# A change to a kernel

A Trainium2 kernel in raw Bass. Each change is traced through the code before it is run; then its result is given, and at the end why.

## The kernel

This version passes the check below. Parts that the changes do not touch are left out, as marked.

~~~python
from contextlib import ExitStack
import numpy as np
import concourse.bass as bass
from concourse import mybir
ALU = mybir.AluOpType
ACT = mybir.ActivationFunctionType
F32 = mybir.dt.float32
F32R = mybir.dt.float32r
BF16 = mybir.dt.bfloat16
I32 = mybir.dt.int32
U32 = mybir.dt.uint32
U8 = mybir.dt.uint8
AX_X = mybir.AxisListType.X
P = 128
HEADS = 16
HEAD_DIM = 32
# ... lines 17 to 25 left out
def at_least(engine, semaphore, value):
    if not isinstance(value, int) or value > 0:
        engine.wait_ge(semaphore, value)
def split_products(nc, out, pairs, first=True, last=True):
    instruction = None
    for n, (lh, ll, rh, rl) in enumerate(pairs):
        for k, (left, right) in enumerate(((lh, rh), (lh, rl), (ll, rh))):
            instruction = nc.tensor.matmul(out, left, right, start=(first and n == 0 and k == 0),
                                           stop=(last and n == len(pairs) - 1 and k == 2))
    return instruction
def stage_attend(nc, T, keep):
    B, S, D = T["x"].shape
    C = D // P
    ST = S // P
    assert (D, S, HEADS * HEAD_DIM) == (512, 256, 512) and B >= 4
    JOBS, _, W = T["w_experts"].shape
    HALF = W // 2
    assert JOBS == HEADS + SHARED_PARTS
    scale = float(HEAD_DIM) ** -0.5
    with ExitStack() as ctx:
        def sb(name, shape, dt=F32):
            return ctx.enter_context(nc.sbuf_tensor(name, shape, dt))
        def sem(name):
            return ctx.enter_context(nc.semaphore(name))
        wk, wq, wv, wo = (sb(n, [P, 2, C, D], F32R) for n in ("wk", "wq", "wv", "wo"))
        wg = sb("wg", [P, C, 16])
        ident = sb("ident", [P, P])
        ones = sb("ones", [P, HEAD_DIM])
        minus_half = sb("minus_half", [P, ST])
        nbias = sb("nbias_all", [P, 1])
        x_in = sb("x_in", [P, ST, D])
        x_res = sb("x_res", [P, ST, D])
        ctx_in = sb("ctx_in", [P, C, S])
        ctx_t = sb("ctx_t", [P, 2, C, S], F32R)
        mask = sb("mask_t", [P, B, ST, S], U8)
        bound = sb("bound", [P, ST, S])
        stats = sb("stats", [P, 2, ST, 6])
        mean_var = sb("mean_var", [P, 2, ST, 2])
        var_eps = sb("var_eps", [P, 2, ST])
        rstd = sb("rstd", [P, 2, ST])
        spacer = sb("spacer", [P, 2])
# ... lines 67 to 74 stand in the diff
        rec = sb("rec", [P, S])
        o_all = sb("o_all", [P, C, S])
        o_t = sb("o_t", [P, 2, C, S], F32R)
        x1 = sb("x1", [P, ST, D])
        xn2 = sb("xn2", [P, ST, D])
        xn2_t = sb("xn2_t", [P, C, S])
        part = sb("expert_part", [P, HALF])
        part_high = sb("expert_part_high", [P, HALF], F32R)
        part_low = sb("expert_part_low", [P, HALF], F32R)
        psum = ctx.enter_context(nc.psum_tensor("attend_banks", [P, 3, 512], F32))
        sc = ctx.enter_context(nc.psum_tensor("attend_scores", [P, ST, 4 * S], F32))
        av = ctx.enter_context(nc.psum_tensor("attend_av", [P, 2, S], F32))
        w_loaded = [sem(f"w_loaded{n}") for n in range(4)]
        consts_loaded = sem("consts_loaded")
        x_loaded, ctx_loaded, mask_loaded, res_loaded, part_loaded = (
            sem(n) for n in ("x_loaded", "ctx_loaded", "mask_loaded", "res_loaded", "part_loaded"))
        xn2_kept, base_stored, xn2t_stored, part_stored = (
            sem(n) for n in ("xn2_kept", "base_stored", "xn2t_stored", "part_stored"))
        zeroed, ident_ready, q_zeroed, consts_made = (
            sem(n) for n in ("zeroed", "ident_ready", "q_zeroed", "consts_made"))
# ... lines 95 to 108 stand in the diff
        tokens = T["x"].rearrange("b (t p) d -> b p t d", p=P)
        base_dram = T["base"].rearrange("b (t p) d -> b p t d", p=P)
        xn2_dram = T["xn2"].rearrange("b (t p) d -> b p t d", p=P)
        parts = T["w_experts"].rearrange("e p (h w) -> e h p w", h=2)
        parts_high = T["w_high"].bitcast(F32).rearrange("e p (h w) -> e h p w", h=2)
        parts_low = T["w_low"].bitcast(F32).rearrange("e p (h w) -> e h p w", h=2)
        def halves(i):
            own = [(i, 0), (i, 1)]
            if isinstance(i, int) and i < 2:
                return own + [(HEADS, i)]
            if isinstance(i, int) and i == B - 1:
                return own + [(HEADS + 1, 0), (HEADS + 1, 1)]
            return own
        def nth_half(i):
            if isinstance(i, int) and i < 2:
                return 3 * i
            return 2 * i + (4 if isinstance(i, int) and i >= B else 2)
        def pick(ap, i, *more):
            if isinstance(i, int):
                return ap[(i, *more)]
            axes = {3: "a p s -> (a p) s", 4: "a p t s -> (a p) t s"}
            ap = ap[(bass.ds(i, 1), *more)]
            return ap.rearrange(axes[len(ap.shape)])
        block = ctx.enter_context(nc.Block())
        @block.sync
        def _(sp):
            def load(dst, src, free, count, loaded):
                at_least(sp, free, count)
                sp.dma_start(dst, src).then_inc(loaded, 16)
            def load_part(e, h, nth):
                load(part[:], pick(parts, e, h), part_low_ready, nth, part_loaded)
            def store_part(e, h, nth):
                at_least(sp, part_high_ready, nth + 1)
                sp.dma_start(pick(parts_high, e, h), part_high[:].bitcast(F32)).then_inc(part_stored, 16)
                at_least(sp, part_low_ready, nth + 1)
                sp.dma_start(pick(parts_low, e, h), part_low[:].bitcast(F32)).then_inc(part_stored, 16)
            def store(dst, src, ready, count, stored):
                at_least(sp, ready, count)
                sp.dma_start(dst, src).then_inc(stored, 16)
            def back_stores(j, i):
                store(pick(base_dram, j), x1[:], x1_ready, ST * (j + 1), base_stored)
                if i is not None:
                    load(x_res[:], pick(tokens, i), x1_ready, ST * i, res_loaded)
                store(pick(xn2_dram, j), xn2[:], xn2_ready, ST * (j + 1), xn2_kept)
                store(pick(T["xn2_t"], j), xn2_t[:], xn2t_ready, ST * (j + 1), xn2t_stored)
            staged = [probs[:, n, :, :, :].rearrange("p t h s -> p (t h s)").rearrange("p (c d) -> p c d", c=C)
                      for n in range(2)]
            load(ctx_in[:], pick(T["ctx_t"], 0), ctx_low, 0, ctx_loaded)
            load(staged[0], T["wk"], w_low, 0, w_loaded[0])
            load(x_in[:], pick(tokens, 0), xn_ready, 0, x_loaded)
            load(staged[1], T["wq"], w_low, 0, w_loaded[1])
            sp.dma_start(wg[:], T["wg"]).then_inc(consts_loaded, 16)
            sp.dma_start(nbias[:], T["nbias"].rearrange("(a b) -> a b", a=1).to_broadcast([P, 1])).then_inc(consts_loaded, 16)
            load(staged[0], T["wv"], w_low, 1, w_loaded[2])
            load(staged[1], T["wo"], w_low, 2, w_loaded[3])
            sp.dma_start(mask[:], T["mask_t"].rearrange("b p t s -> p b t s")).then_inc(mask_loaded, 16)
            load(x_in[:], pick(tokens, 1), xn_ready, ST, x_loaded)
            load(ctx_in[:], pick(T["ctx_t"], 1), ctx_low, 1, ctx_loaded)
            load(x_res[:], pick(tokens, 0), x1_ready, 0, res_loaded)
            load_part(0, 0, 0)
            def body(i, back=True, ahead2=True, more=True):
                split = [(*half, nth_half(i) + n) for n, half in enumerate(halves(i))]
                if ahead2:
                    load(x_in[:], pick(tokens, i + 2), xn_ready, ST * (i + 2), x_loaded)
                    load(ctx_in[:], pick(T["ctx_t"], i + 2), ctx_low, i + 2, ctx_loaded)
                store_part(*split[0])
                load_part(*split[1])
                if back:
                    back_stores(i - 1, i)
                store_part(*split[1])
                for half in split[2:]:
                    load_part(*half)
                    store_part(*half)
                if more:
                    load_part(i + 1, 0, split[-1][2] + 1)
            body(0, back=False)
            body(1)
            with sp.Fori(2, B - 2) as i:
# ... lines 187 to 194 left out
            sp.wait_ge(xn2_kept, 16 * B)
            sp.wait_ge(base_stored, 16 * B)
            sp.wait_ge(xn2t_stored, 16 * B)
            sp.wait_ge(part_stored, 64 * JOBS)
        @block.gpsimd
        def _(pool):
            nc.gpsimd.memset(ident[:], 0.0).then_inc(zeroed, 1)
            nc.gpsimd.memset(minus_half[:], -0.5).then_inc(consts_made, 1)
            nc.gpsimd.memset(ones[:], 1.0).then_inc(consts_made, 1)
            nc.gpsimd.memset(eps[:], LN_EPS).then_inc(consts_made, 1)
            pool.wait_ge(zeroed, 1)
            nc.gpsimd.affine_select(out=ident[:], in_=ident[:], compare_op=ALU.not_equal, fill=1.0, base=0,
                                    pattern=[[-1, P]], channel_multiplier=1).then_inc(ident_ready, 1)
            nc.gpsimd.memset(q_diag[:], 0.0).then_inc(q_zeroed, 1)
            pool.wait_ge(consts_made, 3)
            def inverse_std(which, n, var, eps_ready, done):
                at_least(pool, var, ST * (n + 1))
                nc.gpsimd.tensor_tensor(var_eps[:, which, :], mean_var[:, which, :, 1], eps[:],
                                        ALU.add).then_inc(eps_ready, 1)
                at_least(pool, eps_ready, n + 1)
                nc.gpsimd.tensor_tensor(rstd[:, which, :], var_eps[:, which, :], minus_half[:], ALU.pow).then_inc(done, 1)
            def context_low(n):
                at_least(pool, ctx_high, n + 1)
                nc.gpsimd.tensor_tensor(ctx_t[:, 1, :, :], ctx_in[:], ctx_t[:, 0, :, :].bitcast(F32),
                                        ALU.subtract).then_inc(ctx_low, 1)
            def expert_low(nth):
                at_least(pool, part_high_ready, nth + 1)
                at_least(pool, part_stored, 32 * nth)
                nc.gpsimd.tensor_tensor(part_low[:], part[:], part_high[:].bitcast(F32),
                                        ALU.subtract).then_inc(part_low_ready, 1)
            def output_low(i, c):
                at_least(pool, o_high, 4 * i + c + 1)
                nc.gpsimd.tensor_tensor(o_t[:, 1, c, :], o_all[:, c, :], o_t[:, 0, c, :].bitcast(F32),
                                        ALU.subtract).then_inc(o_low, 1)
            def body(i, back=True, next1=True, next2=True):
                if next1:
                    context_low(i + 1)
                expert_low(nth_half(i))
                if back:
                    inverse_std(1, i - 1, var2, eps2, rstd2)
                output_low(i, 0)
# ... lines 236 to 256 left out
        def _(pe):
            def transposes(n, t):
# ... lines 259 to 263 left out
                for c in range(C):
                    last = nc.tensor.transpose(psum[:, bank, c * P:(c + 1) * P], xn[:, t, c * P:(c + 1) * P], ident[:])
                last.then_inc(xn_turned, 1)
            def project(out, w, source, u):
                for cc in range(2):
                    channels = slice((2 * u + cc) * P, (2 * u + cc + 1) * P)
                    last = split_products(nc, out[:, cc * S:(cc + 1) * S],
# ... lines 271 to 273 left out
            def q_unit(n, u):
# ... lines 275 to 278 left out
                project(psum[:, (2, 0)[u], :], wq, xn_t, u).then_inc(q_done, 1)
            def k_unit(n, u):
                at_least(pe, w_low, 1)
                at_least(pe, ctx_low, n + 1)
                if u == 0:
                    at_least(pe, k_ready, 2 * n)
                    at_least(pe, x1_ready, ST * (n - 1))
                else:
                    at_least(pe, k_ready, 2 * n + 1)
                    at_least(pe, xn2t_ready, ST * (n - 1))
                project(psum[:, 1, :], wk, ctx_t, u).then_inc(k_done, 1)
            def v_unit(n, t):
                at_least(pe, w_low, 3)
                if t == 0:
                    at_least(pe, q_ready, 2 * n + 1)
                    at_least(pe, gate_ready, n - 1)
                else:
                    at_least(pe, q_ready, 2 * n + 2)
                tile = slice(t * P, (t + 1) * P)
                split_products(nc, psum[:, 2 - 2 * t, :],
                               [(ctx_t[:, 0, c, tile], ctx_t[:, 1, c, tile], wv[:, 0, c, :], wv[:, 1, c, :])
                                for c in range(C)]).then_inc(v_done, 1)
            def scores(i, c):
# ... lines 302 to 311 stand in the diff
                at_least(pe, v_ready, ST * (i + 1))
                at_least(pe, o_ready, 4 * i + c)
                for what in range(2):
                    for st in range(ST):
                        for j in range(4):
                            h = 4 * c + j
                            left = ones[:] if what else v_nat[:, st, h * HEAD_DIM:(h + 1) * HEAD_DIM]
                            last = nc.tensor.matmul(av[32 * j:32 * j + 32, what, :], left, probs[:, c % 2, st, j, :],
                                                    start=(st == 0), stop=(st == ST - 1), tile_position=(0, 32 * j),
                                                    skip_group_check=True)
                last.then_inc(av_ready, 1)
            def o_unit(j, t):
                at_least(pe, o_low, 4 * (j + 1))
                at_least(pe, xn2t_ready, ST * j)
                if t == 0:
                    if isinstance(j, int) and j == B - 1:
                        at_least(pe, v_ready, ST * B)
                    else:
                        at_least(pe, v_ready, ST * (j + 2))
                    bank = 0
                else:
                    if isinstance(j, int) and j == B - 1:
# ... lines 334 to 338 left out
                split_products(nc, psum[:, bank, :],
                               [(o_t[:, 0, c, tile], o_t[:, 1, c, tile], wo[:, 0, c, :], wo[:, 1, c, :])
                                for c in range(C)]).then_inc(o_done, 1)
            def xn2t_unit(j, t, more):
# ... lines 343 to 348 left out
                for c in range(C):
                    last = nc.tensor.transpose(psum[:, t, c * P:(c + 1) * P], xn2[:, t, c * P:(c + 1) * P], ident[:])
                last.then_inc(xn2_turned, 1)
            def gate_unit(j, more):
# ... lines 353 to 356 left out
                for t in range(ST):
                    for c in range(C):
                        last = nc.tensor.matmul(psum[:, 2, 16 * t:16 * t + 16], xn2_t[:, c, t * P:(t + 1) * P], wg[:, c, :],
                                                start=(c == 0), stop=(c == C - 1))
                last.then_inc(gate_done, 1)
# ... lines 362 to 402 left out
            pe.wait_ge(consts_loaded, 16 * 2)
            pe.wait_ge(consts_made, 3)
            pe.wait_ge(q_zeroed, 1)
            pe.wait_ge(w_low, 4)
# ... lines 407 to 418 left out
        def _(act):
            copy = nc.scalar.copy
            def context_high(n):
                at_least(act, ctx_loaded, 16 * (n + 1))
                at_least(act, v_done, ST * n)
                copy(ctx_t[:, 0, :, :], ctx_in[:]).then_inc(ctx_high, 1)
            def tokens_high(n, t):
                at_least(act, xn_turned, ST * n + t + 1)
# ... lines 427 to 444 stand in the diff
                copy(v_nat[:, t, :], psum[:, 2 - 2 * t, :]).then_inc(v_ready, 1)
            def xn2t_out(j, t):
                at_least(act, xn2_turned, ST * j + t + 1)
                at_least(act, xn2t_stored, 16 * j)
                at_least(act, gate_done, j)
                copy(xn2_t[:, :, t * P:(t + 1) * P], psum[:, t, :].rearrange("p (c s) -> p c s", c=C)).then_inc(xn2t_ready, 1)
            def gate_out(j):
                at_least(act, gate_done, j + 1)
                copy(keep["logits"][:, bass.ds(j * ST, ST), :],
                     psum[:, 2, 0:16 * ST].rearrange("p (t e) -> p t e", t=ST)).then_inc(gate_ready, 1)
            def output_high(i, c):
                at_least(act, o_ready, 4 * i + c + 1)
                if c == 0:
                    at_least(act, o_done, ST * i)
                copy(o_t[:, 0, c, :], o_all[:, c, :]).then_inc(o_high, 1)
            def expert_high(nth):
                at_least(act, part_loaded, 16 * (nth + 1))
                at_least(act, part_stored, 32 * nth)
# ... lines 463 to 493 stand in the diff
            staged = [probs[:, n, :, :, :].rearrange("p t h s -> p (t h s)").rearrange("p (c d) -> p c d", c=C)
                      for n in range(2)]
            def weight_high(n):
                act.wait_ge(w_loaded[n], 16)
                copy((wk, wq, wv, wo)[n][:, 0, :, :], staged[n % 2]).then_inc(w_high, 1)
# ... lines 499 to 515 stand in the diff
                body(i)
            body(B - 1, more=False)
            xn2t_out(B - 1, 0)
            xn2t_out(B - 1, 1)
            gate_out(B - 1)
            for nth in range(nth_half(B), nth_half(HEADS)):
                expert_high(nth)
        @block.vector
        def _(dve):
# ... lines 525 to 531 left out
            def normalise(dst, src, which, n, rstd_done, done):
                at_least(dve, rstd_done, n + 1)
                for t in range(ST):
                    nc.vector.tensor_scalar(dst[:, t, :], src[:, t, :], mean_var[:, which, t, 0:1], rstd[:, which, t:t + 1],
                                            ALU.subtract, ALU.mult).then_inc(done, 1)
# ... lines 537 to 543 left out
            def tokens_low(n, t):
                at_least(dve, xn_high, ST * n + t + 1)
                tile = slice(t * P, (t + 1) * P)
                nc.vector.tensor_tensor(xn_t[:, 1, :, tile], psum[:, 2 - 2 * t, :].rearrange("p (c s) -> p c s", c=C),
                                        xn_t[:, 0, :, tile].bitcast(F32), ALU.subtract).then_inc(xn_low, 1)
            def residual(j):
                at_least(dve, res_loaded, 16 * (j + 1))
                at_least(dve, base_stored, 16 * j)
                for t in range(ST):
                    at_least(dve, o_done, ST * j + t + 1)
                    nc.vector.tensor_tensor(x1[:, t, :], psum[:, t, :], x_res[:, t, :], ALU.add).then_inc(x1_ready, 1)
                at_least(dve, x1_ready, ST * (j + 1))
                moments(x1, 1, j, stats2, var2)
            def normalise2(j):
# ... lines 558 to 582 stand in the diff
                at_least(dve, den_ready, 4 * i + c + 1)
                nc.vector.reciprocal(rec[:], den[:]).then_inc(rec_ready, 1)
                at_least(dve, rec_ready, 4 * i + c + 1)
# ... lines 586 to 611 stand in the diff
                      for n in range(2)]
            def weight_low(n):
                w = (wk, wq, wv, wo)[n]
                dve.wait_ge(w_high, n + 1)
                nc.vector.tensor_tensor(w[:, 1, :, :], staged[n % 2], w[:, 0, :, :].bitcast(F32),
                                        ALU.subtract).then_inc(w_low, 1)
            weight_low(0)
# ... lines 619 to 634 stand in the diff
                body(i)
            body(B - 2, more2=False)
            body(B - 1, more=False, more2=False)
            residual(B - 1)
            normalise2(B - 1)
class SharedExpertSteps:
    pass
def shared_expert(nc, T, ctx, w, name, first, count, store_sums):
    _, P_, C, S = T["xn2_t"].shape
    D, ST = C * P, S // P
    assert count % 2 == 0 and SHARED_PARTS * T["w_high"].shape[2] == 3 * C * D
    def sb(part, shape, dt=F32):
        return ctx.enter_context(nc.sbuf_tensor(f"{name}_{part}", shape, dt))
    def sem(part):
        return ctx.enter_context(nc.semaphore(f"{name}_{part}"))
    x = sb("tokens", [P, C, S])
    x_t = sb("tokens_split", [P, 2, 2, C, S], F32R)
    silu_g = sb("silu", [P, 2, 2, S])
    h_t = sb("hidden", [P, 2, C, S], F32R)
    total = sb("base", [P, 1 if store_sums else count, ST, D])
    up_ps = ctx.enter_context(nc.psum_tensor(f"{name}_up_ps", [P, 2, 2, 2, S], F32))
    down_ps = ctx.enter_context(nc.psum_tensor(f"{name}_down_ps", [P, ST, D], F32))
    x_loaded, base_loaded, base_stored = (sem(n) for n in ("x_loaded", "base_loaded", "base_stored"))
    up_done, down_done, x_high, x_low, silu_ready, hidden, h_high, h_low, summed = (
        sem(n) for n in ("up_done", "down_done", "x_high", "x_low", "silu_ready", "hidden_ready", "h_high", "h_low",
                         "summed"))
    base = T["base"].rearrange("b (t p) d -> b p t d", p=P)
# ... lines 662 to 686 left out
    def up(pe, n, buffer, half):
        for which in range(2):
# ... lines 689 to 693 left out
            for cc in range(2):
                channels = slice((2 * half + cc) * P, (2 * half + cc + 1) * P)
                last = split_products(nc, up_ps[:, half, which, cc, :],
                                      [(w[:, 0, which, c, channels], w[:, 1, which, c, channels],
                                        x_t[:, buffer, 0, c, :], x_t[:, buffer, 1, c, :]) for c in range(C)])
            last.then_inc(up_done, 1)
    def down(pe, n):
        at_least(pe, h_low, 2 * (n + 1))
        at_least(pe, summed, ST * n)
        for t in range(ST):
            tile = slice(t * P, (t + 1) * P)
            split_products(nc, down_ps[:, t, :], [(h_t[:, 0, c, tile], h_t[:, 1, c, tile], w[:, 0, 2, c, :], w[:, 1, 2, c, :])
                                                  for c in range(C)]).then_inc(down_done, 1)
# ... lines 707 to 713 left out
    def tokens_high(act, n, buffer):
        at_least(act, x_loaded, 16 * (n + 1))
        at_least(act, up_done, 4 * (n - 1))
        nc.scalar.copy(x_t[:, buffer, 0, :, :], x[:]).then_inc(x_high, 1)
    def silu(act, n, half):
        at_least(act, up_done, 4 * n + 2 * half + 1)
        at_least(act, h_low, 2 * (n - 1) + half + 1)
        nc.scalar.activation(silu_g[:, half, :, :], up_ps[:, half, 0, :, :], ACT.Silu).then_inc(silu_ready, 1)
    def hidden_high(act, n, half):
        at_least(act, hidden, 2 * n + half + 1)
        at_least(act, down_done, ST * n)
        nc.scalar.copy(h_t[:, 0, 2 * half:2 * half + 2, :], silu_g[:, half, :, :]).then_inc(h_high, 1)
    def scalar(act):
        def step(n, buffer, more=True):
# ... lines 728 to 742 left out
    def tokens_low(dve, n):
        at_least(dve, x_high, n + 1)
        nc.vector.tensor_tensor(x_t[:, n % 2, 1, :, :], x[:], x_t[:, n % 2, 0, :, :].bitcast(F32),
                                ALU.subtract).then_inc(x_low, 1)
    def hide(dve, n, half):
        at_least(dve, silu_ready, 2 * n + half + 1)
        at_least(dve, up_done, 4 * n + 2 * half + 2)
        nc.vector.tensor_tensor(silu_g[:, half, :, :], up_ps[:, half, 1, :, :], silu_g[:, half, :, :],
                                ALU.mult).then_inc(hidden, 1)
    def hidden_low(dve, n, half):
        at_least(dve, h_high, 2 * n + half + 1)
        nc.vector.tensor_tensor(h_t[:, 1, 2 * half:2 * half + 2, :], silu_g[:, half, :, :],
                                h_t[:, 0, 2 * half:2 * half + 2, :].bitcast(F32), ALU.subtract).then_inc(h_low, 1)
    def add_base(dve, n):
        at_least(dve, base_loaded, 16 * (n + 1))
        for t in range(ST):
            at_least(dve, down_done, ST * n + t + 1)
            nc.vector.tensor_tensor(sums(n)[:, t, :], down_ps[:, t, :], sums(n)[:, t, :], ALU.add).then_inc(summed, 1)
# ... lines 761 to 784 left out
def stage_route(nc, T, keep, plan, shared_w, batches):
# ... lines 786 to 791 left out
    with ExitStack() as ctx:
        def sb(name, shape, dt=F32):
            return ctx.enter_context(nc.sbuf_tensor(name, shape, dt))
        def sem(name):
            return ctx.enter_context(nc.semaphore(name))
# ... lines 797 to 845 left out
        scores_ready, step, made, counted, places_ready, places_split, lane_hot_ready, block_hot_ready, pairs_summed = (
            sem(n) for n in ("sigmoid_ready", "dve_step", "route_consts", "counted", "places_ready", "places_split",
                             "lane_hot_ready", "block_hot_ready", "pairs_summed"))
        shared_w_loaded = sem("shared_w_loaded")
        chosen_ready, constants_zeroed = sem("chosen_ready"), sem("constants_zeroed")
        block = ctx.enter_context(nc.Block())
        @block.sync
        def _(sp):
# ... lines 854 to 856 left out
            sp.wait_ge(shared.base_stored, 16 * shared.count)
        @block.scalar
        def _(act):
            nc.scalar.activation(scores[:], keep["logits"][:], ACT.Sigmoid).then_inc(scores_ready, 1)
# ... lines 861 to 906 left out
        def _(dve):
# ... lines 908 to 914 left out
            dve.wait_ge(scores_ready, 1)
# ... lines 916 to 925 left out
            def ranks(values, out, work, n, between=lambda: None):
                for e in range(n):
# ... lines 928 to 930 left out
                    last = v.memset(work[:, :, e, e:e + 1], 0.0)
                    if e < n - 1:
                        last = v.tensor_tensor(work[:, :, e, e + 1:n], values[:, :, e + 1:n],
# ... lines 934 to 989 left out
            v.tensor_scalar(block_of[:], block_of[:], 1.0 / P, None, ALU.mult).then_inc(places_split, 1)
# ... lines 991 to 995 left out
            def block_hots(start, end):
                for n in range(start, end):
                    k, t = n // NT, n % NT
                    at_least(dve, pairs_summed, n - RING + 1)
                    v.scalar_tensor_tensor(out=block_hot[:, n % RING, :, :],
# ... lines 1001 to 1003 left out
                                           op0=ALU.is_equal, op1=ALU.mult).then_inc(block_hot_ready, 1)
# ... lines 1005 to 1047 left out
def stage_experts(nc, T, keep, plan):
    BLOCKS = keep["blocks"]
    D, C, F = 512, 4, 256
# ... lines 1051 to 1054 left out
    with ExitStack() as ctx:
        def sb(name, shape, dt=F32):
            return ctx.enter_context(nc.sbuf_tensor(name, shape, dt))
        def sem(name):
            return ctx.enter_context(nc.semaphore(name))
# ... lines 1060 to 1067 left out
        rows_ps = ctx.enter_context(nc.psum_tensor("rows_ps", [P, 2, D], F32))
        up_ps = ctx.enter_context(nc.psum_tensor("up_ps", [P, 2, 2 * F], F32))
        hid_ps = ctx.enter_context(nc.psum_tensor("hid_ps", [P, 2, 512], F32))
        down_ps = ctx.enter_context(nc.psum_tensor("down_ps", [P, 2, D], F32))
        zeroed, ident_ready = sem("zeroed2"), sem("ident_ready2")
        weights_loaded = [sem(f"weights_loaded{turn}") for turn in range(TURNS)]
        rows_loaded = [sem(f"rows_loaded{turn}") for turn in range(4)]
        stored = [sem(f"result_stored{turn}") for turn in range(4)]
        turned, up_ready, hidden_turned, down_ready = (
            sem(n) for n in ("rows_turned", "up_ready", "hidden_turned", "down_ready"))
        rows_high, rows_ready, silu_ready, hidden_ready, hid_high, hid_ready, result_ready = (
            sem(n) for n in ("rows_high", "rows_ready", "silu2_ready", "hidden_ready", "hid_high", "hid_ready",
# ... lines 1080 to 1118 left out
        def _(sp):
            def store(b, turn):
                dst = sorted_y[bass.ds(b, 1)].rearrange("a p d -> (a p) d") if not isinstance(b, int) else sorted_y[b]
                sp.wait_ge(result_ready, b + 1)
                sp.dma_start(dst, result[:, turn, :]).then_inc(stored[turn], 16)
# ... lines 1124 to 1128 left out
            for turn in range(4):
                sp.wait_ge(stored[turn], 16 * (BLOCKS // 4))
        @block.tensor
        def _(pe):
            def turn_rows(b, turn, nth):
# ... lines 1134 to 1136 left out
                for c in range(C):
                    last = nc.tensor.transpose(rows_ps[:, s, c * P:(c + 1) * P], rows[:, turn, c * P:(c + 1) * P], ident[:])
                last.then_inc(turned, 1)
            def up(b, turn, nth, half):
# ... lines 1141 to 1147 left out
                last = split_products(nc, up_ps[:, s, :],
# ... lines 1149 to 1152 left out
                if half == 1:
                    last.then_inc(up_ready, 1)
            def turn_hidden(b, s):
                pe.wait_ge(hidden_ready, b + 1)
                at_least(pe, hid_ready, b - 1)
                for c in range(FC):
                    last = nc.tensor.transpose(hid_ps[:, s, c * P:(c + 1) * P], hidden[:, s, c * P:(c + 1) * P], ident[:])
                last.then_inc(hidden_turned, 1)
# ... lines 1161 to 1192 left out
        def _(act):
            def rows_out(b, s):
                act.wait_ge(turned, b + 1)
                at_least(act, up_ready, b - 1)
                nc.scalar.copy(rows_t[:, s, 0, :], rows_ps[:, s, :]).then_inc(rows_high, 1)
            def hidden_out(b, s):
                act.wait_ge(hidden_turned, b + 1)
                at_least(act, down_ready, b - 1)
                nc.scalar.copy(hidden_t[:, s, 0, :], hid_ps[:, s, 0:F]).then_inc(hid_high, 1)
# ... lines 1202 to 1221 left out
        def _(dve):
            def rows_low(b, s):
                dve.wait_ge(rows_high, b + 1)
                nc.vector.tensor_tensor(rows_t[:, s, 1, :], rows_ps[:, s, :], rows_t[:, s, 0, :].bitcast(F32),
                                        ALU.subtract).then_inc(rows_ready, 1)
            def hide(b, s):
                dve.wait_ge(silu_ready, b + 1)
                at_least(dve, hidden_turned, b - 1)
                nc.vector.tensor_tensor(hidden[:, s, :], up_ps[:, s, F:2 * F], silu_g[:, s, :], ALU.mult).then_inc(hidden_ready, 1)
            def hidden_low(b, s):
                dve.wait_ge(hid_high, b + 1)
                nc.vector.tensor_tensor(hidden_t[:, s, 1, :], hid_ps[:, s, 0:F], hidden_t[:, s, 0, :].bitcast(F32),
                                        ALU.subtract).then_inc(hid_ready, 1)
# ... lines 1235 to 1259 left out
def stage_combine(nc, T, keep, plan, shared_w, batches):
    NT = keep["tiles"]
    D = 512
    with ExitStack() as ctx:
        def sb(name, shape, dt=F32):
            return ctx.enter_context(nc.sbuf_tensor(name, shape, dt))
        def sem(name):
            return ctx.enter_context(nc.semaphore(name))
# ... lines 1268 to 1271 left out
        gathered = [sem(f"gathered{s}") for s in range(DEPTH)]
        base_loaded = [sem(f"base_loaded{s}") for s in range(DEPTH)]
        out_stored = [sem(f"out_stored{s}") for s in range(DEPTH)]
        last_stored = sem("last_stored")
        added = sem("added")
        B, S, _ = T["x"].shape
        first = B - batches
        shared = shared_expert(nc, T, ctx, shared_w, "shared_last", first, batches, store_sums=False)
        ST = S // P
# ... lines 1281 to 1289 left out
        base = T["base"].rearrange("b (t p) d -> (b t) p d", p=P)
# ... lines 1291 to 1303 left out
        def _(sp):
            def load_base(t):
                at_least(sp, out_stored[t % DEPTH], 16 * (t // DEPTH))
                sp.dma_start(total[:, t % DEPTH, :], base[t]).then_inc(base_loaded[t % DEPTH], 16)
# ... lines 1308 to 1310 left out
            for t in range(NT):
                for step in shared_steps(t):
                    shared.transfers(sp, step)
                sp.wait_ge(added, TOP_K * (t + 1))
                sp.dma_start(out[t], sum_of(t)).then_inc(out_stored[t % DEPTH] if t < stored_tiles else last_stored, 16)
                if t + LOOK < stored_tiles:
                    load_base(t + LOOK)
            for s in range(DEPTH):
                sp.wait_ge(out_stored[s], 16 * len(range(s, stored_tiles, DEPTH)))
            sp.wait_ge(last_stored, 16 * (NT - stored_tiles))
# ... lines 1321 to 1333 left out
        def _(dve):
            for t in range(NT):
# ... lines 1336 to 1343 left out
                for k in range(TOP_K):
                    at_least(dve, added, TOP_K * t + k)
                    nc.vector.scalar_tensor_tensor(out=sum_of(t), in0=picked[:, s, k, :],
                                                   scalar=plan["weight"][:, k, t:t + 1], in1=sum_of(t),
                                                   op0=ALU.mult, op1=ALU.add).then_inc(added, 1)
def program(nc, T):
    B, S, D = T["x"].shape
    NT = B * S // P
    BLOCKS = NT * TOP_K + HEADS
    last = 2 * (4 * B // 16)
    T = dict(T)
    T["xn2"] = nc.dram_tensor("xn2_rows", [B, S, D], F32).ap()
    T["xn2_t"] = nc.dram_tensor("xn2_columns", [B, P, D // P, S], F32).ap()
    T["w_high"] = nc.dram_tensor("weights_high", T["w_experts"].shape, F32R).ap()
    T["w_low"] = nc.dram_tensor("weights_low", T["w_experts"].shape, F32R).ap()
    T["base"] = nc.dram_tensor("base_rows", [B, S, D], F32).ap()
    T["sorted_y"] = nc.dram_tensor("sorted_y", [BLOCKS * P, D], F32).ap()
# ... lines 1361 to 1365 left out
    ):
        plan = {"place": place, "weight": weight, "table": table, "token": token}
        keep = {"tiles": NT, "blocks": BLOCKS}
        with nc.sbuf_tensor("logits_all", [P, NT, HEADS], F32) as logits, ExitStack() as ctx:
# ... lines 1370 to 1375 left out
def lay_out(inputs):
    x = np.ascontiguousarray(inputs["x"])
    B, S, D = x.shape
# ... lines 1379 to 1402 left out
def kernel(**inputs):
# ... lines 1404 to 1407 left out
    T = {name[3:]: nc.dram_tensor(name, a.shape, mybir.dt.from_np(a.dtype), kind="ExternalInput").ap()
         for name, a in arrays.items()}
    T["out"] = nc.dram_tensor("out_rows", inputs["x"].shape, F32, kind="ExternalOutput").ap()
# ... lines 1411 to 1413 left out
~~~

## The check

Each version is built for the chip and then run in the instruction-level simulator with its race detector on. The run must end, and the outputs must be finite and agree with the reference within bounds. A version can fail by a data race, a semaphore race, a deadlock, NaN or inf, wrong values, a read of memory that it has not written, or a refusal by the build. The simulator fills memory that was never written with NaN and refuses most reads of bytes that still belong to an earlier tile.

## Change 1, to the kernel above

~~~diff
--- before.py
+++ after.py
@@ -67,8 +67,8 @@
         eps = sb("eps", [P, ST])
         xn = sb("xn", [P, ST, D])
         xn_t = sb("xn_t", [P, 2, C, S], F32R)
-        q_diag = sb("q_diag", [P, C, 4, S])
-        k_t = sb("k_t", [P, C, S])
+        q_diag = sb("q_diag", [P, 2, C, 4, S], F32R)
+        k_t = sb("k_t", [P, 2, C, S], F32R)
         v_nat = sb("v_nat", [P, ST, D])
         probs = sb("probs", [P, 2, ST, 4, S])
         den = sb("den", [P, S])
@@ -95,14 +95,15 @@
         xn_turned, q_done, k_done, v_done, o_done, xn2_turned, gate_done, scores_ready, av_ready = (
             sem(n) for n in ("xn_turned", "q_done", "k_done", "v_done", "o_done", "xn2_turned", "gate_done",
                              "scores_ready", "av_ready"))
-        w_high, ctx_high, xn_high, q_ready, k_ready, v_ready, xn2t_ready, gate_ready, o_high, part_high_ready = (
-            sem(n) for n in ("w_high", "ctx_high", "xn_high", "q_ready", "k_ready", "v_ready", "xn2t_ready",
+        w_high, ctx_high, xn_high, q_high, k_high, v_ready, xn2t_ready, gate_ready, o_high, part_high_ready = (
+            sem(n) for n in ("w_high", "ctx_high", "xn_high", "q_high", "k_high", "v_ready", "xn2t_ready",
                              "gate_ready", "o_high", "part_high_ready"))
+        positive, probs_ready = sem("positive"), sem("probs_ready")
         w_low, xn_low, stats1, var1, xn_ready, stats2, var2, xn2_ready, x1_ready, bound_ready = (
             sem(n) for n in ("w_low", "xn_low", "stats1", "var1", "xn_ready", "stats2", "var2", "xn2_ready",
                              "x1_ready", "bound_ready"))
-        clipped, probs_ready, den_ready, rec_ready, o_ready = (
-            sem(n) for n in ("clipped", "probs_ready", "den_ready", "rec_ready", "o_ready"))
+        q_ready, k_ready, masked, den_ready, rec_ready, o_ready = (
+            sem(n) for n in ("q_ready", "k_ready", "masked", "den_ready", "rec_ready", "o_ready"))
         eps1, rstd1, eps2, rstd2, ctx_low, o_low, part_low_ready = (
             sem(n) for n in ("eps1", "rstd1", "eps2", "rstd2", "ctx_low", "o_low",
                              "part_low_ready"))
@@ -302,10 +303,12 @@
                 at_least(pe, q_ready, 2 * i + c // 2 + 1)
                 at_least(pe, k_ready, 2 * i + c // 2 + 1)
                 for st in range(ST):
-                    at_least(pe, clipped, 8 * i + 2 * (c - 1) + st + 1)
+                    at_least(pe, positive, 8 * i + 2 * (c - 1) + st + 1)
                     for half in range(2):
-                        last = nc.tensor.matmul(sc[:, st, half * 512:(half + 1) * 512], k_t[:, c, st * P:(st + 1) * P],
-                                                q_diag[:, c, 2 * half:2 * half + 2, :], start=True, stop=True)
+                        tile, heads = slice(st * P, (st + 1) * P), slice(2 * half, 2 * half + 2)
+                        last = split_products(nc, sc[:, st, half * 512:(half + 1) * 512],
+                                              [(k_t[:, 0, c, tile], k_t[:, 1, c, tile],
+                                                q_diag[:, 0, c, heads, :], q_diag[:, 1, c, heads, :])])
                     last.then_inc(scores_ready, 1)
             def attend(i, c):
                 at_least(pe, probs_ready, 8 * i + 2 * c + 2)
@@ -427,18 +430,29 @@
                 at_least(act, q_done, 2 * n)
                 copy(xn_t[:, 0, :, t * P:(t + 1) * P],
                      psum[:, 2 - 2 * t, :].rearrange("p (c s) -> p c s", c=C)).then_inc(xn_high, 1)
-            def q_out(n, u):
+            def queries_high(n, u):
                 at_least(act, q_done, 2 * n + u + 1)
                 at_least(act, scores_ready, 8 * (n - 1) + 4 * (u + 1))
                 for h in range(4):
                     part = slice(32 * h, 32 * h + 32)
-                    last = nc.scalar.mul(q_diag[part, 2 * u:2 * u + 2, h, :],
-                                         psum[part, (2, 0)[u], :].rearrange("p (c s) -> p c s", c=2), scale)
-                last.then_inc(q_ready, 1)
-            def k_out(n, u):
+                    last = copy(q_diag[part, 0, 2 * u:2 * u + 2, h, :],
+                                psum[part, (2, 0)[u], :].rearrange("p (c s) -> p c s", c=2))
+                last.then_inc(q_high, 1)
+            def keys_high(n, u):
                 at_least(act, k_done, 2 * n + u + 1)
                 at_least(act, scores_ready, 8 * (n - 1) + 4 * (u + 1))
-                copy(k_t[:, 2 * u:2 * u + 2, :], psum[:, 1, :].rearrange("p (c s) -> p c s", c=2)).then_inc(k_ready, 1)
+                copy(k_t[:, 0, 2 * u:2 * u + 2, :], psum[:, 1, :].rearrange("p (c s) -> p c s", c=2)).then_inc(k_high, 1)
+            def relu(i, c):
+                at_least(act, av_ready, 4 * i + c - 1)
+                for st in range(ST):
+                    at_least(act, scores_ready, 8 * i + 2 * c + st + 1)
+                    nc.scalar.activation(probs[:, c % 2, st, :, :].rearrange("p h s -> p (h s)"), sc[:, st, :], ACT.Relu,
+                                         bias=nbias[:, 0:1], scale=scale).then_inc(positive, 1)
+            def square(i, c):
+                for st in range(ST):
+                    at_least(act, masked, 8 * i + 2 * c + st + 1)
+                    x = probs[:, c % 2, st, :, :].rearrange("p h s -> p (h s)")
+                    nc.scalar.activation(x, x, ACT.Square).then_inc(probs_ready, 1)
             def v_out(n, t):
                 at_least(act, v_done, ST * n + t + 1)
                 at_least(act, av_ready, 4 * n)
@@ -463,31 +477,40 @@
                 copy(part_high[:], part[:]).then_inc(part_high_ready, 1)
             def body(i, back=True, more=True):
                 j, n = i - 1, i + 1
+                relu(i, 0)
                 if more:
                     context_high(n)
+                square(i, 0)
                 expert_high(nth_half(i))
                 if more:
                     tokens_high(n, 0)
+                relu(i, 1)
+                if more:
                     tokens_high(n, 1)
-                    k_out(n, 0)
+                square(i, 1)
+                if more:
+                    keys_high(n, 0)
+                    queries_high(n, 0)
                 output_high(i, 0)
-                if more:
-                    q_out(n, 0)
+                relu(i, 2)
                 if back:
                     xn2t_out(j, 0)
                     xn2t_out(j, 1)
+                square(i, 2)
                 output_high(i, 1)
                 if back:
                     gate_out(j)
+                relu(i, 3)
                 expert_high(nth_half(i) + 1)
-                if more:
-                    q_out(n, 1)
+                square(i, 3)
+                if more:
+                    queries_high(n, 1)
                 output_high(i, 2)
                 if more:
-                    k_out(n, 1)
+                    keys_high(n, 1)
+                    v_out(n, 0)
                 output_high(i, 3)
                 if more:
-                    v_out(n, 0)
                     v_out(n, 1)
                 for n in range(2, len(halves(i))):
                     expert_high(nth_half(i) + n)
@@ -499,17 +522,19 @@
             context_high(0)
             weight_high(0)
             weight_high(1)
-            k_out(0, 0)
-            k_out(0, 1)
+            keys_high(0, 0)
+            keys_high(0, 1)
             weight_high(2)
             tokens_high(0, 0)
             tokens_high(0, 1)
             act.wait_ge(q_zeroed, 1)
-            q_out(0, 0)
+            queries_high(0, 0)
             weight_high(3)
-            q_out(0, 1)
+            queries_high(0, 1)
             v_out(0, 0)
             v_out(0, 1)
+            act.wait_ge(consts_loaded, 16 * 2)
+            act.wait_ge(w_low, 4)
             body(0, back=False)
             body(1)
             with act.Fori(2, B - 1) as i:
@@ -558,25 +583,29 @@
                 at_least(dve, xn2_kept, 16 * j)
                 normalise(xn2, x1, 1, j, rstd2, xn2_ready)
             def make_bound(i):
-                at_least(dve, clipped, 8 * i)
+                at_least(dve, masked, 8 * i)
                 big = float(np.finfo(np.float32).max)
                 for t in range(ST):
                     part = mask[:, i, t, :] if isinstance(i, int) else mask[:, bass.ds(i, 1), t, :].rearrange("p a s -> p (a s)")
                     nc.vector.tensor_scalar(bound[:, t, :], part, -big, big, ALU.mult, ALU.add).then_inc(bound_ready, 1)
-            def probabilities(i, c):
+            def queries_low(n, u):
+                at_least(dve, q_high, 2 * n + u + 1)
+                for h in range(4):
+                    part = slice(32 * h, 32 * h + 32)
+                    last = nc.vector.tensor_tensor(q_diag[part, 1, 2 * u:2 * u + 2, h, :],
+                                                   psum[part, (2, 0)[u], :].rearrange("p (c s) -> p c s", c=2),
+                                                   q_diag[part, 0, 2 * u:2 * u + 2, h, :].bitcast(F32), ALU.subtract)
+                last.then_inc(q_ready, 1)
+            def keys_low(n, u):
+                at_least(dve, k_high, 2 * n + u + 1)
+                nc.vector.tensor_tensor(k_t[:, 1, 2 * u:2 * u + 2, :], psum[:, 1, :].rearrange("p (c s) -> p c s", c=2),
+                                        k_t[:, 0, 2 * u:2 * u + 2, :].bitcast(F32), ALU.subtract).then_inc(k_ready, 1)
+            def apply_mask(i, c):
                 at_least(dve, bound_ready, ST * (i + 1))
-                at_least(dve, av_ready, 4 * i + c - 1)
                 for st in range(ST):
-                    at_least(dve, scores_ready, 8 * i + 2 * c + st + 1)
-                    nc.vector.scalar_tensor_tensor(
-                        out=probs[:, c % 2, st, :, :], in0=sc[:, st, :].rearrange("p (h s) -> p h s", h=4),
-                        scalar=nbias[:, 0:1], in1=bound[:, st:st + 1, :].to_broadcast([P, 4, S]),
-                        op0=ALU.add, op1=ALU.min).then_inc(clipped, 1)
-                for st in range(ST):
-                    at_least(dve, clipped, 8 * i + 2 * c + st + 1)
-                    x = probs[:, c % 2, st, :, :].rearrange("p h s -> p (h s)")
-                    nc.vector.scalar_tensor_tensor(out=x, in0=x, scalar=0.0, in1=x, op0=ALU.max,
-                                                   op1=ALU.mult).then_inc(probs_ready, 1)
+                    at_least(dve, positive, 8 * i + 2 * c + st + 1)
+                    x = probs[:, c % 2, st, :, :]
+                    nc.vector.tensor_tensor(x, x, bound[:, st:st + 1, :].to_broadcast([P, 4, S]), ALU.min).then_inc(masked, 1)
             def divide(i, c):
                 at_least(dve, av_ready, 4 * i + c + 1)
                 nc.vector.tensor_scalar(den[:], av[:, 1, :], NORM_EPS, None, ALU.add).then_inc(den_ready, 1)
@@ -586,26 +615,32 @@
                 nc.vector.tensor_tensor(o_all[:, c, :], av[:, 0, :], rec[:], ALU.mult).then_inc(o_ready, 1)
             def body(i, back=True, more=True, more2=True):
                 j, n = i - 1, i + 1
-                probabilities(i, 0)
+                apply_mask(i, 0)
                 if back:
                     residual(j)
                 if more:
                     tokens_low(n, 0)
-                probabilities(i, 1)
+                apply_mask(i, 1)
                 if more:
                     tokens_low(n, 1)
-                divide(i, 0)
+                    keys_low(n, 0)
                 if back:
                     normalise2(j)
+                divide(i, 0)
+                if more:
+                    queries_low(n, 0)
                 if more2:
                     moments1(n + 1)
-                probabilities(i, 2)
+                apply_mask(i, 2)
                 divide(i, 1)
                 if more2:
                     normalise1(n + 1)
-                probabilities(i, 3)
+                apply_mask(i, 3)
+                if more:
+                    queries_low(n, 1)
                 divide(i, 2)
                 if more:
+                    keys_low(n, 1)
                     make_bound(n)
                 divide(i, 3)
             staged = [probs[:, n, :, :, :].rearrange("p t h s -> p (t h s)").rearrange("p (c d) -> p c d", c=C)
@@ -619,16 +654,18 @@
             moments1(0)
             normalise1(0)
             weight_low(1)
+            keys_low(0, 0)
+            keys_low(0, 1)
             weight_low(2)
             tokens_low(0, 0)
             tokens_low(0, 1)
+            queries_low(0, 0)
             weight_low(3)
+            queries_low(0, 1)
             moments1(1)
             normalise1(1)
             dve.wait_ge(mask_loaded, 16)
-            dve.wait_ge(consts_loaded, 16 * 2)
             make_bound(0)
-            dve.wait_ge(w_low, 4)
             body(0, back=False)
             body(1)
             with dve.Fori(2, B - 2) as i:
~~~

### Trace

1. Hunks in order.
- Hunk 1: `q_diag` becomes [P, 2, C, 4, S] F32R and `k_t` becomes [P, 2, C, S] F32R.
- Hunk 2: adds `q_high`, `k_high`, `positive`, `masked`. `clipped` goes.
- Hunk 3: `scores` waits on `positive` and uses three products per half.
- Hunk 4 (ACT): `queries_high`, `keys_high`, `relu`, `square`.
- Hunk 5: ACT body order; `v_out(n, 0)` moves ahead of `output_high(i, 3)`.
- Hunk 6: ACT prelude gains waits on `consts_loaded` and `w_low`.
- Hunk 7 (DVE): `queries_low`, `keys_low`, `apply_mask`; `make_bound` waits on `masked`.
- Hunk 8: DVE body order.
- Hunk 9: DVE prelude; its `consts_loaded` and `w_low` waits go.

2. Space in bytes per partition. `q_diag` goes from 4·4·256·4 = 16384 to 32768, and `k_t` from 4096 to 8192. Growth is 20480, which is large enough to need the whole sum.
- Four weights, 2·4·512·4 each: 65536.
- `wg` 256, `ident` 512, `ones` 128, `minus_half` 8, `nbias` 4: 66444.
- `x_in`, `x_res`, `ctx_in`: 78732. `ctx_t` 8192: 86924. `bound` 2048: 88972.
- `stats` 96, `mean_var` 32, `var_eps` 16, `rstd` 16, `spacer` 8, `eps` 8: 89148.
- `xn` 4096, `xn_t` 8192: 101436. `q_diag`: 134204. `k_t`: 142396.
- `v_nat` 4096, `probs` 16384: 162876. `den`, `rec`: 164924.
- `o_all` 4096, `o_t` 8192: 177212. `x1`, `xn2`, `xn2_t`: 189500.
- Part buffers: `SHARED_PARTS * T["w_high"].shape[2] == 3 * C * D` = 6144. `halves` names jobs HEADS and HEADS+1, so SHARED_PARTS is 2, W = 3072 and HALF = 1536. Three buffers of 6144: 207932.
- Then `mask`, B·2·256 = 512B, and the outer `logits_all`, 2B·16·4 = 128B, live throughout. The plan tensors are also live, with sizes left out.

3. The Trainium skill's SBUF page gives 224 KiB active less 16 KiB DMA descriptor scratch, about 208 KiB or 212992 bytes. Room for 640B plus the plan is about 5,000 bytes. B = 4 needs 2560 plus plan and may fit. B = 8 needs 5120 and narrowly misses before the plan. B = 16 needs 10240, for 218172, over by about 5180. Which B holds? The input shapes are not printed. `assert ... B >= 4` permits 4, but both engine loops, `Fori(2, B - 2)` and `Fori(2, B - 1)`, are written for a steady middle. `nth_half(B)` to `nth_half(HEADS)` is empty exactly at B = 16, one expert per batch. At B = 4 it would leave 24 halves in a tail. The printed structure favours B = 16. Before the change that B sums to 197692 plus plan, which fits. The suspicion stays open only through B and any unseen scratch setting.

4. Do the operands obey the engines? `relu` reads PSUM `sc[:, st, :]`, two banks, and writes SBUF. `queries_low` has one PSUM and one SBUF input. `apply_mask` has two SBUF inputs, both from partition 0. Score matmuls have F32R on both sides, 512 output columns, one bank. The Pool `memset` of `q_diag` is SBUF only. All are legal by the printed shapes.

5. The arithmetic: formerly (scaled q·k + nbias), min bound, max 0, squared. Now `relu` forms max(scale·s + nbias, 0), `apply_mask` takes min with 0 or big, and `square` squares. These are equal values; only the low·low product is dropped.

6. `probs` overwrite: `relu(i, c)` waits `av_ready` 4i+c−1. For c=0 that is attend(i−1, 2), and for c=1 it is 4i, attend(i−1, 3); both are the last readers of that half. Within one c, `positive`, `masked`, `probs_ready` reach 8i+2c+st+1 in turn. `attend` waits 8i+2c+2.

7. `sc` reuse: at i=0, c=1, st=0 PE waits `positive` ≥ 1; at i=2, c=0, st=1 it waits 16, the end of relu(1, 3). Each wait covers exactly the reader of that pair of banks.

8. `q_diag` and `k_t` reuse: `scores_ready, 8 * (n - 1) + 4 * (u + 1)` at n=1, u=0 is 4, after scores(0,0) and (0,1), the readers of chunks 0 and 1. The low half follows `q_high` or `k_high`. PE waits `q_ready` and `k_ready`, now from DVE, the last PSUM reader; banks 2, 0 and 1 are therefore released after both engines. `k_unit` waits `k_ready` 2n, the right count.

9. Staging: who frees `probs` from weights? ACT's `act.wait_ge(w_low, 4)` precedes relu(0, 0). `nbias` is now read by ACT after `consts_loaded` 32. DVE no longer reads it, so its removed wait is not missed. `q_zeroed` precedes queries_high(0, 0), and queries_low follows through `q_high`.

10. Prelude cycles: keys_low(0,0) follows weight_low(1), whose weight_high(1) ACT issues before keys_high(0,0). keys_low(0,0) lets k_unit(0,1) run, then keys_high(0,1). queries_high(0,0) precedes weight_high(3), matching DVE. No cycle among these.

11. Body cycles: could `v_out(n, 0)` block `output_high(i, 3)`? `o_unit(i, 0)` waits `v_ready` ST·(i+2), so it follows v_unit(n, 1) on PE; v_unit does not need `o_high`. DVE has keys_low(n,0) before `normalise2(j)`, and queries_low(n,0) before apply_mask(i,2), while ACT has queries_high(n,0) before relu(i,2). PE's body order is in lines left out, so a cycle through q_unit and attend(i,2) cannot be excluded or shown. The last trip, `more=False`, drops both sides of each pair alike.

12. Weighing: synchronisation, values and operands close where lines are printed. The one excess is in step 2: 207932 bytes of fixed tensors plus 640B plus plan against about 212992, exceeded for any B of 8 or more. Allocation is met before any run. The forecast is a build refusal for lack of SBUF, with a pass if B is 4 or the reserve is smaller than stated.

Verdict before the run: the build refuses it (chance of passing: 42 in 100).

### Result

The version was refused by the build.

~~~text
AssertionError: ran out of SBUF while allocating tensor expert_part_high (dt.float32r[128, 1536]); need 6144B, have 2912B (base=226432, top=229344)
  line 1448, in kernel: program(nc, T)
  line 1408, in program: stage_attend(nc, T, keep)
  line 82, in stage_attend: part_high = sb("expert_part_high", [P, HALF], F32R)
  line 47, in sb: return ctx.enter_context(nc.sbuf_tensor(name, shape, dt))
~~~

## Trying a fix

Step 2 found this SBUF excess. `expert_part_high` needs 6144B and has 2912B between base=226432 and top=229344; `expert_part_low` needs another 6144B. The shortage is therefore 9376B within the 20480B added, and a repair must free that much without shrinking the split operands.

~~~diff
--- before.py
+++ after.py
@@ -76,10 +76,9 @@
         o_all = sb("o_all", [P, C, S])
         o_t = sb("o_t", [P, 2, C, S], F32R)
-        x1 = sb("x1", [P, ST, D])
+        x1 = x_res
         xn2 = sb("xn2", [P, ST, D])
         xn2_t = sb("xn2_t", [P, C, S])
-        part = sb("expert_part", [P, HALF])
+        part = sb("expert_part", [P, HALF], F32R)
         part_high = sb("expert_part_high", [P, HALF], F32R)
-        part_low = sb("expert_part_low", [P, HALF], F32R)
         psum = ctx.enter_context(nc.psum_tensor("attend_banks", [P, 3, 512], F32))
         sc = ctx.enter_context(nc.psum_tensor("attend_scores", [P, ST, 4 * S], F32))
@@ -138,10 +137,10 @@
                 sp.dma_start(dst, src).then_inc(loaded, 16)
             def load_part(e, h, nth):
-                load(part[:], pick(parts, e, h), part_low_ready, nth, part_loaded)
+                load(part[:].bitcast(F32), pick(parts, e, h), part_stored, 32 * nth, part_loaded)
             def store_part(e, h, nth):
                 at_least(sp, part_high_ready, nth + 1)
                 sp.dma_start(pick(parts_high, e, h), part_high[:].bitcast(F32)).then_inc(part_stored, 16)
                 at_least(sp, part_low_ready, nth + 1)
-                sp.dma_start(pick(parts_low, e, h), part_low[:].bitcast(F32)).then_inc(part_stored, 16)
+                sp.dma_start(pick(parts_low, e, h), part[:].bitcast(F32)).then_inc(part_stored, 16)
             def store(dst, src, ready, count, stored):
                 at_least(sp, ready, count)
@@ -149,7 +148,7 @@
             def back_stores(j, i):
                 store(pick(base_dram, j), x1[:], x1_ready, ST * (j + 1), base_stored)
+                store(pick(xn2_dram, j), xn2[:], xn2_ready, ST * (j + 1), xn2_kept)
                 if i is not None:
-                    load(x_res[:], pick(tokens, i), x1_ready, ST * i, res_loaded)
-                store(pick(xn2_dram, j), xn2[:], xn2_ready, ST * (j + 1), xn2_kept)
+                    load(x_res[:], pick(tokens, i), base_stored, 16 * i, res_loaded)
                 store(pick(T["xn2_t"], j), xn2_t[:], xn2t_ready, ST * (j + 1), xn2t_stored)
             staged = [probs[:, n, :, :, :].rearrange("p t h s -> p (t h s)").rearrange("p (c d) -> p c d", c=C)
@@ -222,5 +221,5 @@
                 at_least(pool, part_high_ready, nth + 1)
                 at_least(pool, part_stored, 32 * nth)
-                nc.gpsimd.tensor_tensor(part_low[:], part[:], part_high[:].bitcast(F32),
+                nc.gpsimd.tensor_tensor(part[:], part[:].bitcast(F32), part_high[:].bitcast(F32),
                                         ALU.subtract).then_inc(part_low_ready, 1)
             def output_low(i, c):
@@ -475,5 +474,5 @@
                 at_least(act, part_loaded, 16 * (nth + 1))
                 at_least(act, part_stored, 32 * nth)
-                copy(part_high[:], part[:]).then_inc(part_high_ready, 1)
+                copy(part_high[:], part[:].bitcast(F32)).then_inc(part_high_ready, 1)
             def body(i, back=True, more=True):
                 j, n = i - 1, i + 1
~~~

Writing the low half over `part` frees 6144B and adding the residual over `x_res` frees 4096B. Together that is 10240B against 9376B, leaving 864B. The next part load waits for both stores, and the next residual load follows `xn2_ready` and the base store. Both waits name work issued earlier. The remaining risks are a part load ahead of its predecessor's store in left-out lines, and a cycle through the unprinted PE order, which the refusal hid. Chance of passing: 70 in 100.

The patched version was refused by the build.

~~~text
AssertionError: memset: ap has dtype dt.float32r, which MEMSET cannot write (the compiler back end fails NEFF generation with NCC_IXCG864, an ISA check); memset a float32 bitcast of the access pattern instead, ap.bitcast(dt.float32), which fills it with the constant's float32 bits (a float32r matmul truncates the low 12 mantissa bits of whatever the tile holds)
  line 1447, in kernel: program(nc, T)
  line 1407, in program: stage_attend(nc, T, keep)
  line 199, in stage_attend: @block.gpsimd
  line 208, in _: nc.gpsimd.memset(q_diag[:], 0.0).then_inc(q_zeroed, 1)
~~~

### A second try, on top of the first

The first fault is gone: the build now allocates every SBUF tensor of `stage_attend` and stops at line 208, a second fault that it hid. Hunk 1 of the change turned `q_diag` from F32 into `[P, 2, C, 4, S]` of F32R, while the Pool line `nc.gpsimd.memset(q_diag[:], 0.0).then_inc(q_zeroed, 1)` stayed as it was. The message says that MEMSET cannot write dt.float32r; step 4 of the trace passed this operand for its memory alone. The block-diagonal zeros in both halves must still be written, since `queries_high` and `queries_low` fill only one head's 32 partitions at a time. A float32 bitcast supplies them, and zero has no low mantissa bits to lose. The other printed memsets on Pool name F32 tensors, so this is the one place.

~~~diff
--- before.py
+++ after.py
@@ -206,5 +206,5 @@
             nc.gpsimd.affine_select(out=ident[:], in_=ident[:], compare_op=ALU.not_equal, fill=1.0, base=0,
                                     pattern=[[-1, P]], channel_multiplier=1).then_inc(ident_ready, 1)
-            nc.gpsimd.memset(q_diag[:], 0.0).then_inc(q_zeroed, 1)
+            nc.gpsimd.memset(q_diag[:].bitcast(F32).rearrange("p n c h s -> p (n c h s)"), 0.0).then_inc(q_zeroed, 1)
             pool.wait_ge(consts_made, 3)
             def inverse_std(which, n, var, eps_ready, done):
~~~

The memset now writes a float32 view of the same 32768 bytes per partition, flattened to one free dimension, and `q_zeroed` still precedes `queries_high(0, 0)` and every score matmul. The bytes and counts do not change. What stays open is what the build refusals hid: operand checks on later lines, a cycle through the unprinted PE order, and the new waits on `part_stored` and `base_stored` against left-out SP lines. Those waits follow their stores in the printed bodies. Chance of passing: 77 in 100.

The patched version passed the check.

The passing run confirms both repairs together: the stage fits with 864B spare, and the float32 view of `q_diag` is accepted. The patch cures both faults for the check and keeps the split scores. The patched version was not run on a chip. It gives up overlap: each next part load waits for both stores, and each next residual load waits for the base store and `normalise2`. The two savings were not tested apart.

## Why change 1 failed

The allocator's bound in the first message decides: all tensors open at once, those opened outside the stage included, must end no higher than top. Before the change the stage ended 11104 bytes under it. The second rule is in the other message: MEMSET cannot write float32r, so a memset of this tensor has to go through a bitcast view of another dtype, here float32. The old `q_diag` was F32, which kept that line legal. The full allocation hid this fault, because the build never reached the engine blocks.

On a chip. The build refuses this version, so no program exists and nothing reaches a chip.

The trace in hindsight. The forecast of a refusal for lack of SBUF was right, and steps 2 and 3 decided it. The sum of 207932 recounts correctly. Step 3's "is empty exactly at B = 16" is false: `range(nth_half(B), nth_half(HEADS))` is empty for larger B too, for example range(38, 34) at 17. Its 212992 came from the Trainium skill's SBUF page. The message prints top=229344 and does not show where the first tensor starts, so how the scratch is counted stays open, and so does B. The 5180 excess at B = 16 left out the plan tensors, whose sizes are not printed. Step 4's "All are legal by the printed shapes" is false: the Pool `memset` of `q_diag` had become a float32r write, and the second run refused it. For the same reason step 12 is wrong that the operands close and that a B of 4 or a smaller reserve would give a pass: the memset is refused at any size. Step 11's doubt about a cycle is answered by the patched version, which ran to its end with the tensor engine's body unedited.

To carry over. When a change splits resident tensors into high and low halves, add up every tensor open at the same time, including those opened outside the stage, and compare the growth with the spare bytes before tracing any semaphore. Then check every instruction that writes a tensor whose dtype changed, unedited memsets included.
